# A change to a kernel

A Trainium2 kernel in raw Bass. Each change is traced through the code before it is run; then its result is given, and at the end why.

## The inputs

From the reference program:

~~~python
kernel_name = 'mk_flamingo_gated_d4_seqx_r4_757df6'
~~~

The reference program's inputs, by name, type and shape:

~~~text
x: float32 [4, 512, 512]
itok_BxS_13_99985: int32 [4, 512]
ctx_2048: float32 [4, 512, 512]
mask_BxS2_ik0: int32 [4, 512]
g_xattn: float32 [4]
g_ffn: float32 [4]
L0_ffn_W_up: float32 [2048, 512]
L0_ffn_W_gate: float32 [2048, 512]
L0_ffn_W_down: float32 [512, 2048]
L1_xattn_Wq: float32 [512, 512]
L1_xattn_bq: float32 [512]
L1_xattn_Wkv: float32 [512, 1024]
L1_xattn_bkv: float32 [1024]
L1_xattn_Wp: float32 [512, 512]
L1_xattn_bp: float32 [512]
L1_ffn_w_gate: float32 [2048, 512]
L1_ffn_w_up: float32 [2048, 512]
L1_ffn_w_down: float32 [512, 2048]
L1_ffn_ln_weight: float32 [2048]
L2_xattn_Wq: float32 [512, 512]
L2_xattn_bq: float32 [512]
L2_xattn_Wk: float32 [512, 512]
L2_xattn_bk: float32 [512]
L2_xattn_Wv: float32 [512, 512]
L2_xattn_bv: float32 [512]
L2_xattn_Wo: float32 [512, 512]
L2_xattn_bo: float32 [512]
L2_xattn_ln_gamma: float32 [512]
L2_xattn_ln_beta: float32 [512]
L2_xattn_residual_scale: float32 []
L2_ffn_w_fc: float32 [2048, 512]
L2_ffn_w_proj: float32 [512, 2048]
L3_ffn_weight: float32 [512, 512]
L3_ffn_bias: float32 [512]
~~~

## The kernel

This version passes the check below. Parts that the changes do not touch are left out, as marked.

~~~python
from collections import namedtuple
from contextlib import ExitStack, contextmanager
import concourse.bass as bass
from concourse import mybir
ALU = mybir.AluOpType
ACT = mybir.ActivationFunctionType
F32 = mybir.dt.float32
F16 = mybir.dt.float16
I32 = mybir.dt.int32
I16 = mybir.dt.int16
AX = mybir.AxisListType
RADD = bass.bass_isa.ReduceOp.add
RMAX = bass.bass_isa.ReduceOp.max
P = 128
D = 512
DC = D // P
N = 2048
T = N // P
B = 4
GT = 512
G = N // GT
TG = GT // P
# ... lines 23 to 56 left out
def stage(k, *names):
    k.blocks += 1
    sems = [k.nc.alloc_semaphore(f"{n}_{k.blocks}") for n in names]
# ... lines 60 to 65 left out
        s.block = ctx.enter_context(k.nc.Block())
        yield s
    k.nc.clear_and_free_semaphores(sems)
    k.nc.all_engine_barrier()
@contextmanager
def memory(k):
    with ExitStack() as ctx:
        k.stages += 1
# ... lines 74 to 79 stand in the diff
        def _(sp):
            sp.dma_start(k.gate[:, 0:4], k.i.g_xattn.partition_broadcast(P)).then_inc(s.gates_loaded, 16)
            sp.dma_start(k.gate[:, 4:8], k.i.g_ffn.partition_broadcast(P)).then_inc(s.gates_loaded, 16)
        @s.block.gpsimd
        def _(pool):
            pool.memset(k.ident32[:], 0.0).then_inc(s.ident_step, 1)
            pool.wait_ge(s.ident_step, 1)
            pool.affine_select(out=k.ident32[:], in_=k.ident32[:], compare_op=ALU.not_equal, fill=1.0,
                               base=0, pattern=[[-1, P]], channel_multiplier=1).then_inc(s.ident_step, 1)
            pool.wait_ge(s.ident_step, 2)
            pool.tensor_copy(k.ident[:], k.ident32[:])
        @s.block.scalar
        def _(act):
            act.wait_ge(s.gates_loaded, 32)
            act.activation(k.gate[:], k.gate[:], ACT.Tanh)
# ... lines 95 to 105 left out
    dve.tensor_scalar(s.var[:], k.mv[:, :, 1], LN_EPS, None, ALU.add).then_inc(s.var_ready, 1)
    dve.wait_ge(s.rstd_ready, 2)
def layernorm_root(k, s, pool):
    pool.memset(s.power[:], -0.5).then_inc(s.rstd_ready, 1)
# ... lines 110 to 116 stand in the diff
        loaded = s[:R]
        layernorm_buffers(k, s)
        rows = s.sb("rows", [P, R, D], F32)
        parts = s.sb("parts", [P, R, 2, D], F16)
        normalise = source is None and tiles is None
        def row(i, u):
            return rows[:, u, :] if tiles is None else tiles[:, :, R * i + u, :]
        def part(u, l):
            return parts[:, u, l, :] if tiles is None else parts[:, u, l, :].rearrange("p (h d) -> p h d", d=HD)
        if source is not None:
            rows_of = source.rearrange("(t p) d -> p t d", p=P)
            @s.block.sync
            def _(sp):
                if load_x:
                    sp.dma_start(k.x[:], k.x_in.rearrange("(t p) d -> p t d", p=P)).then_inc(s.x_loaded, 16)
                with sp.Fori(0, T // R) as i:
                    for u in range(R):
# ... lines 134 to 141 stand in the diff
                for u in range(R):
                    if source is not None:
                        act.wait_ge(loaded[u], 16 * i + 16)
                    elif tiles is None:
                        act.wait_ge(s.rows_ready, R * i + u + 1)
                    act.wait_ge(s.copied, R * i + u + 1)
                    act.activation(part(u, 0), row(i, u), ACT.Copy).then_inc(s.hi_ready, 1)
        @s.block.gpsimd
        def _(pool):
            if normalise:
                layernorm_root(k, s, pool)
            with pool.Fori(0, T // R) as i:
                for u in range(R):
                    pool.wait_ge(s.hi_ready, R * i + u + 1)
                    if tiles is not None:
                        pool.wait_ge(s.ready, 1)
                    pool.tensor_tensor(part(u, 1), row(i, u), part(u, 0), ALU.subtract).then_inc(s.parts_ready, 1)
        @s.block.tensor
        def _(pe):
            with pe.Fori(0, T // R) as i:
                for u in range(R):
                    pe.wait_ge(s.parts_ready, R * i + u + 1)
                    pe.wait_ge(s.copied, R * i + u + 1)
                    for m in range(2 * DC):
                        t = pe.transpose(k.ps16[:, u, cols(m, P)], parts[:, u, m // DC, cols(m % DC, P)],
                                         k.ident[:])
                    t.then_inc(s.turned, 1)
# ... lines 169 to 191 left out
            turn_of(T // R - 1, False)
def experts(k, hT, cT):
    UNITS = E * (D // P)
    LAG = 2
# ... lines 196 to 202 stand in the diff
        masked = s.sb("masked", [P, A, GT], F32)
        prod = s.sb("prod", [P, A, GT], F32)
        hid = s.sb("hid", [P, Q, 2, GT], F16)
        @s.block.sync
# ... lines 207 to 212 stand in the diff
                def up(n):
                    e, f = n // DC, n % DC
                    pe.wait_ge(s.prod_ready, UNITS * g + max(n - A + 1, 0))
                    for m, (lw, lx) in enumerate(PARTS):
                        for c in range(DC):
                            i = pe.matmul(k.ps[:, n % A, :], cT[:, lw, c, e * D + f * P:e * D + (f + 1) * P],
                                          hT[:, lx, c, bass.ds(g * GT, GT)], start=(m == c == 0),
                                          stop=(m == 2 and c == DC - 1))
                    i.then_inc(s.a_ready, 1)
                def down(n):
                    e, f = n // DC, n % DC
                    if n == 0:
                        pe.wait_ge(s.y_used, TG * g)
                    pe.wait_ge(s.hid_ready, UNITS * g + n + 1)
                    for t in range(TG):
                        for m, (lh, lw) in enumerate(PARTS):
                            i = pe.matmul(k.ps[:, YB + t, :], hid[:, n % Q, lh, cols(t, P)],
                                          cT[:, lw, f, cols(e, D)], start=(n == m == 0),
                                          stop=(n == UNITS - 1 and m == 2))
                    i.then_inc(s.hid_used, 1)
# ... lines 233 to 239 left out
        def _(act):
            with act.Fori(0, G) as g:
                def hi(n):
                    act.wait_ge(s.prod_ready, UNITS * g + n + 1)
                    act.wait_ge(s.hid_used, UNITS * g + max(n - Q + 1, 0))
# ... lines 245 to 252 left out
        def _(pool):
            with pool.Fori(0, G) as g:
                for n in range(UNITS):
                    if n == 0:
                        pool.wait_ge(s.masks_ready, g + 1)
                    pool.wait_ge(s.silu_ready, UNITS * g + n + 1)
                    pool.tensor_tensor(masked[:, n % A, :], silu[:, n % A, :],
                                       mask[:, n // DC, :], ALU.mult).then_inc(s.masked_ready, 1)
        @s.block.vector
        def _(dve):
            v = Steps(dve, s.mask_steps)
            dve.wait_ge(s.ids_loaded, 16)
            with v.loop(G, E + 1) as g:
                for e in range(1, E):
                    v.done(dve.tensor_scalar(mask[:, e, :], ids[:, bass.ds(g * GT, GT)],
# ... lines 268 to 270 left out
                dve.tensor_tensor(mask[:, 2, :], mask[:, 2, :], mask[:, 3, :],
                                  ALU.subtract).then_inc(s.masks_ready, 1)
# ... lines 273 to 283 left out
                dve.wait_ge(s.hid_used, UNITS * (g + 1))
                for t in range(TG):
                    x = k.x[:, TG * g + t, :]
                    dve.scalar_tensor_tensor(x, k.ps[:, YB + t, :], k.gate[:, 0:1], x, ALU.mult,
                                             ALU.add).then_inc(s.y_used, 1)
# ... lines 289 to 295 left out
def load_next(sp, s, following):
    if following is not None:
        w, nat = following
        S = w.shape[0] * w.shape[1] // P // SLAB
        load_slabs(sp, nat, w, [s.next_loaded] * S)
        sp.wait_ge(s.next_loaded, 16 * S)
def ternary_weights(k, w, out, scale, floor, add, nat, here, following=None):
# ... lines 303 to 305 left out
    S = R * width // SLAB
    with stage(k, *(f"slab{j}_loaded" for j in range(S)), "next_loaded", "vsteps", "sum_ready", "total_ready", "slab_ready", "turned", "copied") as s:
        loaded = s[:S]
        if nat is None:
# ... lines 310 to 321 left out
        def _(sp):
            if not here:
                load_slabs(sp, nat, w, loaded)
            load_next(sp, s, following)
        @s.block.gpsimd
        def _(pool):
            pool.wait_ge(s.sum_ready, 1)
            pool.partition_all_reduce(total[:], sums[:], P, RADD).then_inc(s.total_ready, 1)
# ... lines 330 to 351 left out
        def _(pe):
            for b in range(0, len(blocks), BANK):
                pe.wait_ge(s.slab_ready, (b + BANK) * P // SLAB if (b + BANK) * P % SLAB == 0
                           else (b + BANK) * P // SLAB + 1)
                if b >= 4 * BANK:
                    pe.wait_ge(s.copied, b // BANK - 3)
                for m in range(BANK):
                    t = pe.transpose(k.ps16[:, b // BANK % 4, cols(m, P)], tern[:, cols(b + m, P)], k.ident[:])
                t.then_inc(s.turned, 1)
# ... lines 361 to 373 left out
def ternary_ffn(k, hT, w, scale, factor):
    LAG, Q = 2, 4
    YB = 4
    with stage(k, "ug_ready", "silu_ready", "prod_ready", "hi_ready", "hid_ready",
               "hid_used", "y_used") as s:
        silu = s.sb("silu", [P, 3, GT], F32)
        prod = s.sb("prod", [P, 3, GT], F32)
        hid = s.sb("hid", [P, Q, 2, GT], F16)
        @s.block.tensor
        def _(pe):
            with pe.Fori(0, G) as g:
                def up(n):
                    pe.wait_ge(s.silu_ready, FC * g + max(n - 1, 0))
                    pe.wait_ge(s.prod_ready, FC * g + max(n - 1, 0))
                    for j, wt in enumerate((w.up, w.gate)):
                        for l in range(2):
                            for c in range(DC):
                                i = pe.matmul(k.ps[:, 2 * (n % 2) + j, :], wt[:, c, cols(n, P)],
                                              hT[:, l, c, bass.ds(g * GT, GT)], start=(l == c == 0),
                                              stop=(l == 1 and c == DC - 1))
                    i.then_inc(s.ug_ready, 1)
                def down(n):
                    if n == 0:
                        pe.wait_ge(s.y_used, TG * g)
# ... lines 398 to 402 left out
                    i.then_inc(s.hid_used, 1)
# ... lines 404 to 410 left out
        def _(act):
            with act.Fori(0, G) as g:
                def hi(n):
                    act.wait_ge(s.prod_ready, FC * g + n + 1)
                    act.wait_ge(s.hid_used, FC * g + max(n - Q + 1, 0))
# ... lines 416 to 424 left out
        def _(dve):
            with dve.Fori(0, G) as g:
# ... lines 427 to 435 left out
                        lo(n - 1)
                lo(FC - 1)
                dve.wait_ge(s.hid_used, FC * (g + 1))
                for t in range(TG):
# ... lines 440 to 446 stand in the diff
        nat = s.sb("nat", [P, C, width], F32)
        @s.block.sync
# ... lines 449 to 454 stand in the diff
            for c in range(C):
                if row_factor is not None:
                    act.activation(nat[:, c, :], nat[:, c, :], ACT.Copy,
                                   scale=row_factor[:, c:c + 1]).then_inc(s.scaled, 1)
                    act.wait_ge(s.scaled, c + 1)
                act.activation(out[:, 0, c, :], nat[:, c, :], ACT.Copy).then_inc(s.hi_ready, 1)
        @s.block.vector
        def _(dve):
# ... lines 463 to 469 stand in the diff
        bias_bc = s.sb("bias_bc", [P, D], F32)
        rows = s.sb("rows", [P, 2, D], F32)
        scaled = s.sb("scaled", [P, 2, D], F32)
        f16 = s.sb("f16", [P, 2, L, D], F16)
# ... lines 474 to 477 left out
        def _(sp):
            sp.dma_start(bias_bc[:], bias.partition_broadcast(P)).then_inc(s.bias_loaded, 16)
        @s.block.tensor
        def _(pe):
            pe.nop().then_inc(s.turned, 1)
            def project(t, u):
                pe.wait_ge(s.biased, max(t - 1, 0) if isinstance(t, int) else t - 1)
                for m, (lx, lw) in enumerate(PARTS):
                    for c in range(DC):
                        i = pe.matmul(k.ps[:, u, :], src[:, lx, c, bass.ds(t * P, P)], w[:, lw, c, :],
                                      start=(m == c == 0), stop=(m == 2 and c == DC - 1))
                i.then_inc(s.projected, 1)
            def turn(t, u):
                pe.wait_ge(s.parts_ready, t + 1)
                pe.wait_ge(s.copied, max(t - 1, 0) if isinstance(t, int) else t - 1)
# ... lines 493 to 508 stand in the diff
        def _(dve):
            v = Steps(dve, s.vsteps)
            dve.wait_ge(s.bias_loaded, 16)
            with v.loop(T // 2, 10) as i:
                for u in range(2):
# ... lines 514 to 522 left out
                    if sq is not None:
                        dve.tensor_copy(sq[:, t, :], step[:, u, :])
# ... lines 525 to 553 left out
        def _(act):
            out = ints if parts is None else parts
# ... lines 556 to 577 left out
def quantised_values(k, cT, w, bias, values, sv):
    with stage(k, "bias_loaded", "vsteps", "projected", "biased", "numbers_ready", "turned", "copied") as s:
        bias_c = s.sb("bias_c", [P, DC], F32)
        vT = s.sb("vT", [P, DC, N], F32)
        numbers = s.sb("numbers", [P, 2, N], F16)
        inv = s.sb("inv", [P, DC], F32)
        @s.block.sync
        def _(sp):
            sp.dma_start(bias_c[:], bias.rearrange("(c p) -> p c", p=P),
                         allow_slow_non_contiguous=True).then_inc(s.bias_loaded, 16)
        @s.block.tensor
        def _(pe):
            for n in range(DC * G):
                o, g = n // G, n % G
                if n >= 4:
                    pe.wait_ge(s.biased, n - 3)
                for m, (lw, lx) in enumerate(PARTS):
                    for c in range(DC):
                        i = pe.matmul(k.ps[:, n % 4, :], w[:, lw, c, D + o * P:D + (o + 1) * P],
                                      cT[:, lx, c, cols(g, GT)], start=(m == c == 0), stop=(m == 2 and c == DC - 1))
# ... lines 598 to 609 left out
        def _(act):
            act.wait_ge(s.bias_loaded, 16)
            for n in range(DC * G):
                o, g = n // G, n % G
                act.wait_ge(s.projected, n + 1)
                act.activation(vT[:, o, cols(g, GT)], k.ps[:, n % 4, :], ACT.Identity,
                               bias=bias_c[:, o:o + 1]).then_inc(s.biased, 1)
# ... lines 617 to 622 left out
        def _(dve):
            v = Steps(dve, s.vsteps)
            for o in range(DC):
                dve.wait_ge(s.biased, G * (o + 1))
# ... lines 627 to 634 left out
def attention_quantised(k, qT, sq, kT, values, o):
    LN255 = 5.541263545158426
    HALF = N // 2
# ... lines 638 to 641 left out
    with stage(k, "loaded0", "loaded1", "loaded2", "padded", "scored", "shift_ready", "exp_ready", "vsteps", "psteps",
# ... lines 643 to 645 left out
        qs = s.sb("qs", [P, R, N], F16)
        ks = s.sb("ks", [P, R, N], F16)
        prob = s.sb("prob", [P, R, N], I16)
# ... lines 649 to 664 left out
        def _(sp):
            for head in range(H):
                c, a, b = head // 4, head % 4, head % R
                if head >= R:
                    sp.wait_ge(s.scored, 2 * T * (head - R + 1))
                for l in range(2):
                    sp.dma_start(qs[cols(l, HD), b, :], qT[cols(a, HD), c, :]).then_inc(loaded[b], 16)
                    sp.dma_start(ks[cols(l, HD), b, :], kT[cols(a, HD), l, c, :]).then_inc(loaded[b], 16)
        @s.block.gpsimd
        def _(pool):
# ... lines 675 to 684 left out
            for head in range(H):
# ... lines 686 to 688 left out
                tiles = cols(head, T)
                v.done(pool.tensor_tensor(sums[:, tiles], z[:, 0, tiles], z[:, 1, tiles], ALU.add))
                v.done(pool.tensor_tensor(sums[:, tiles], sums[:, tiles], minus_one[:].broadcast_to([P, T]), ALU.pow))
                v.done(pool.tensor_tensor(o[:, head, :, :], o[:, head, :, :],
                                          sums[:, tiles].unsqueeze(2).broadcast_to([P, T, HD]), ALU.mult))
        @s.block.tensor
        def _(pe):
# ... lines 696 to 717 left out
            def tile(n, u, next1, next2, mix_before=None):
                if next2 is not None:
                    score_for_top(n + 2, (0, 1), *next2)
                pe.wait_ge(s.exp_ready, 2 * n + 1)
                if next1 is not None:
# ... lines 723 to 725 left out
                if mix_before is not None:
                    mix(*mix_before)
                if next2 is not None:
                    score_for_top(n + 2, (2, 3), *next2)
                pe.wait_ge(s.exp_ready, 2 * n + 2)
                if next1 is not None:
# ... lines 732 to 764 left out
        def _(act):
            act.preload_act_table(ACT.Exp)
            def exp(n, u, half):
                act.wait_ge(s.scored, 2 * n + half + 1)
                act.activation(prob[:, u, cols(half, HALF)], pair(half).rearrange("p m n -> p (m n)"), ACT.Exp,
                               bias=shift[:, u:u + 1], scale=sq[:, bass.ds(n, 1)],
# ... lines 771 to 789 left out
        def _(dve):
# ... lines 791 to 798 left out
            def shift_of(n, u):
                v.catch_up()
                dve.tensor_scalar(shift[:, u:u + 1], ntop[:], sq[:, bass.ds(n, 1)], LN255, ALU.mult,
# ... lines 802 to 837 left out
def project_and_add(k, src, w, bias, gate):
    with stage(k, "bias_loaded", "bias_scaled", "bias_added", "projected", "added") as s:
        bias_bc = s.sb("bias_bc", [P, D], F32)
        @s.block.sync
        def _(sp):
            sp.dma_start(bias_bc[:], bias.partition_broadcast(P)).then_inc(s.bias_loaded, 16)
        @s.block.tensor
        def _(pe):
            with pe.Fori(0, T // 4) as i:
                for u in range(4):
                    pe.wait_ge(s.added, 4 * i + u + 1)
                    for m, (lx, lw) in enumerate(PARTS):
                        for c in range(DC):
                            j = pe.matmul(k.ps[:, u, :], src[:, lx, c, bass.ds((4 * i + u) * P, P)], w[:, lw, c, :],
                                          start=(m == c == 0), stop=(m == 2 and c == DC - 1))
                    j.then_inc(s.projected, 1)
        @s.block.scalar
        def _(act):
            act.wait_ge(s.bias_loaded, 16)
            act.activation(bias_bc[:], bias_bc[:], ACT.Copy, scale=k.gate[:, gate:gate + 1]).then_inc(s.bias_scaled, 1)
        @s.block.gpsimd
        def _(pool):
            pool.wait_ge(s.bias_scaled, 1)
            for t in range(T):
                pool.tensor_tensor(k.x[:, t, :], k.x[:, t, :], bias_bc[:], ALU.add).then_inc(s.bias_added, 1)
        @s.block.vector
        def _(dve):
            dve.nop().then_inc(s.added, 4)
            with dve.Fori(0, T // 4) as i:
                for u in range(4):
                    x = k.x[:, 4 * i + u, :]
                    dve.wait_ge(s.projected, 4 * i + u + 1)
                    dve.wait_ge(s.bias_added, 4 * i + u + 1)
                    dve.scalar_tensor_tensor(x, k.ps[:, u, :], k.gate[:, gate:gate + 1], x, ALU.mult,
                                             ALU.add).then_inc(s.added, 1)
# ... lines 873 to 882 left out
        def _(pool):
            layernorm_root(k, s, pool)
# ... lines 885 to 910 left out
        def _(pe):
            pe.nop().then_inc(s.turned, 1)
            with pe.Fori(0, T // R) as i:
                for u in range(R):
                    pe.wait_ge(s.numbers_ready, R * i + u + 1)
                    pe.wait_ge(s.copied, R * i + u + 1)
                    for c in range(DC):
                        j = pe.transpose(k.ps16[:, u, cols(c, P)], numbers[:, u, cols(c, P)], k.ident[:])
                    j.then_inc(s.turned, 1)
        @s.block.scalar
        def _(act):
            act.nop().then_inc(s.copied, R)
            with act.Fori(0, T // R) as i:
                for u in range(R):
                    act.wait_ge(s.turned, R * i + u + 2)
                    act.activation(out[:, :, bass.ds((R * i + u) * P, P)],
                                   k.ps16[:, u, 0:D].rearrange("p (c n) -> p c n", c=DC),
                                   ACT.Copy).then_inc(s.copied, 1)
def bit_ffn(k, xT, step, w, scale, gate):
    FW = 512
    NF = F // FW
    with stage(k, "lnw_loaded", "power_ready", "vsteps", "scales_ready", "ug_ready", "silu_ready", "hid_ready", "square_ready",
               "weighted", "rstd_ready", "var_ready", "numbers_ready", "turned", "copied", "y_ready", "y_used") as s:
# ... lines 934 to 955 left out
        def _(sp):
            sp.dma_start(lnw[:], k.i.L1_ffn_ln_weight.partition_broadcast(P)).then_inc(s.lnw_loaded, 16)
        def all_tiles(engine, v, per, first, step_of):
# ... lines 959 to 961 left out
            with engine.Fori(0, T // 2 - 2) if v is None else v.loop(T // 2 - 2, 2 * per) as i:
# ... lines 963 to 967 left out
        def _(pe):
# ... lines 969 to 977 left out
            def down(t, u):
                pe.wait_ge(s.y_used, t + 1)
# ... lines 980 to 1037 left out
        def _(dve):
# ... lines 1039 to 1047 left out
            def add(t, u):
                dve.wait_ge(s.y_ready, t + 1)
                x = k.x[:, bass.ds(t, 1), :].squeeze(1)
                dve.scalar_tensor_tensor(x, k.ps[:, 6 + u, :], ysc[:, u:u + 1], x, ALU.mult, ALU.add).then_inc(s.y_used, 1)
# ... lines 1052 to 1085 left out
            v.done(dve.tensor_scalar(out_scale[:], scale[:, 2:3], k.gate[:, gate:gate + 1], 1.0 / 127.0,
                                     ALU.mult, ALU.mult))
            dve.wait_ge(s.scales_ready, 1)
            dve.nop().then_inc(s.numbers_ready, 2)
            dve.nop().then_inc(s.y_used, 2)
# ... lines 1091 to 1097 stand in the diff
        @s.block.sync
        def _(sp):
            sp.dma_start(bias_c[:], bias.rearrange("(c p) -> p c", p=P),
                         allow_slow_non_contiguous=True).then_inc(s.bias_loaded, 16)
# ... lines 1102 to 1107 stand in the diff
                        for c in range(DC):
                            i = pe.matmul(k.ps[:, o, :], wT[:, lw, c, cols(o, P)],
                                          src[:, lx, c, bass.ds(g * GT, GT)], start=(m == c == 0),
                                          stop=(m == 2 and c == DC - 1))
                    i.then_inc(s.projected, 1)
        @s.block.scalar
        def _(act):
            act.nop().then_inc(s.biased, DC)
            act.wait_ge(s.bias_loaded, 16)
            with act.Fori(0, G) as g:
                for o in range(DC):
                    act.wait_ge(s.lo_ready, DC * g + o + 1)
                    act.wait_ge(s.projected, DC * g + o + 1)
                    act.activation(rows[:, o, :], k.ps[:, o, :], ACT.Identity,
                                   bias=bias_c[:, o:o + 1]).then_inc(s.biased, 1)
                for o in range(DC):
                    act.wait_ge(s.biased, DC * g + o + 1 + DC)
                    act.activation(parts[:, 0, o, bass.ds(g * GT, GT)], rows[:, o, :], ACT.Copy).then_inc(s.hi_ready, 1)
        @s.block.vector
        def _(dve):
            dve.nop().then_inc(s.lo_ready, DC)
            with dve.Fori(0, G) as g:
                for o in range(DC):
                    dve.wait_ge(s.hi_ready, DC * g + o + 1)
                    out = parts[:, 1, o, bass.ds(g * GT, GT)]
                    dve.tensor_tensor(out, rows[:, o, :], parts[:, 0, o, bass.ds(g * GT, GT)],
                                      ALU.subtract).then_inc(s.lo_ready, 1)
def value_projection(k, src, wT, bias, values):
    with stage(k, "bias_loaded", "projected", "added") as s:
        bias_bc = s.sb("bias_bc", [P, D], F32)
        @s.block.sync
        def _(sp):
            sp.dma_start(bias_bc[:], bias.partition_broadcast(P)).then_inc(s.bias_loaded, 16)
        @s.block.tensor
        def _(pe):
            with pe.Fori(0, T // 4) as i:
                for u in range(4):
                    pe.wait_ge(s.added, 4 * i + u + 1)
                    for m, (lx, lw) in enumerate(PARTS):
                        for c in range(DC):
                            j = pe.matmul(k.ps[:, u, :], src[:, lx, c, bass.ds((4 * i + u) * P, P)], wT[:, lw, c, :],
                                          start=(m == c == 0), stop=(m == 2 and c == DC - 1))
                    j.then_inc(s.projected, 1)
        @s.block.vector
        def _(dve):
            dve.nop().then_inc(s.added, 4)
            dve.wait_ge(s.bias_loaded, 16)
            with dve.Fori(0, T // 4) as i:
                for u in range(4):
                    dve.wait_ge(s.projected, 4 * i + u + 1)
                    dve.tensor_tensor(values[:, 4 * i + u, :, :], k.ps[:, u, :].rearrange("p (h d) -> p h d", d=HD),
                                      bias_bc[:].rearrange("p (h d) -> p h d", d=HD), ALU.add).then_inc(s.added, 1)
STACK = ((0, 0), (0, 1), (1, 0), (1, 1))
def load_stack(sp, s, loaded, qs, ks, qT, kT, per_head, head):
# ... lines 1162 to 1164 left out
    for r, (lq, lk) in enumerate(STACK):
        sp.dma_start(qs[cols(r, HD), b, :], qT[cols(a, HD), lq, c, :]).then_inc(loaded[b], 16)
        sp.dma_start(ks[cols(r, HD), b, :], kT[cols(a, HD), lk, c, :]).then_inc(loaded[b], 16)
def load_stacks(sp, s, loaded, qs, ks, qT, kT, per_head):
    for head in range(H):
        load_stack(sp, s, loaded, qs, ks, qT, kT, per_head, head)
def attention_clipped(k, qT, kT, values):
    SCALE = float(HD) ** -0.5
    S = D
    KT = S // P
    with stage(k, "even_loaded", "odd_loaded", "mask_loaded", "mask_ready", "scored", "clipped", "exp_ready", "mixed", "vsteps",
# ... lines 1176 to 1179 left out
        qs = s.sb("qs", [P, 2, N], F16)
        ks = s.sb("ks", [P, 2, N], F16)
# ... lines 1182 to 1191 left out
        parts = s.sb("parts", [P, 2, 2, S], F16)
        @s.block.sync
        def _(sp):
            sp.dma_start(mask_i[:], k.i.mask_BxS2_ik0.rearrange("b (t p) -> p (b t)", p=P),
                         allow_slow_non_contiguous=True).then_inc(s.mask_loaded, 16)
            def store(head):
                sp.wait_ge(s.lo_ready, head + 1)
                for b in range(B):
                    sp.dma_start(qT[cols(head % 4, HD), :, head // 4, b * S:(b + 1) * S],
                                 parts[cols(b, HD), head % 2, :, :]).then_inc(stored[head % 2], 16)
            for head in range(H):
                load_stack(sp, s, loaded, qs, ks, qT, kT, B * KT, head)
# ... lines 1204 to 1210 left out
        def _(pe):
            pe.nop().then_inc(s.mixed, 2)
            def item(head, a, b, following):
                n = B * head + b
                for t in range(KT):
                    pe.wait_ge(s.clipped, KT * n + t + 1)
                    if following is not None:
# ... lines 1218 to 1242 left out
        def _(act):
# ... lines 1244 to 1246 left out
            def exps(n, b):
                for t in range(KT):
                    act.wait_ge(s.clipped, KT * n + t + 1)
                    act.activation(prob[:, b % 2, t, :], prob[:, b % 2, t, :], ACT.Exp,
                                   bias=mbias[:, b * KT + t:b * KT + t + 1],
# ... lines 1252 to 1258 left out
            def hi(head, parity, buffer_free):
                act.wait_ge(stored[parity], buffer_free)
                act.wait_ge(s.divided, head + 3)
                act.activation(parts[:, parity, 0, :], out[:], ACT.Copy).then_inc(s.hi_ready, 1)
            def one_head(head, parity, parts_free=None, last=False):
                for b in range(B):
# ... lines 1265 to 1267 left out
                    if b == 1 and parts_free is not None:
# ... lines 1269 to 1283 left out
        def _(pool):
# ... lines 1285 to 1297 left out
            def lo(head):
                pool.wait_ge(s.hi_ready, head + 1)
                pool.tensor_tensor(parts[:, head % 2, 1, :], out[:], parts[:, head % 2, 0, :],
# ... lines 1301 to 1360 left out
def project_normalise_add(k, src, wT, gate):
    R = 4
    with stage(k, "loaded", "scaled", "beta_added", "projected", "biased", "vsteps", "var_ready", "rstd_ready",
# ... lines 1364 to 1377 left out
        def _(sp):
            sp.dma_start(rs[:], k.i.L2_xattn_residual_scale.partition_broadcast(P)).then_inc(s.loaded, 16)
            sp.dma_start(bo[:], k.i.L2_xattn_bo.partition_broadcast(P)).then_inc(s.loaded, 16)
            sp.dma_start(gamma[:], k.i.L2_xattn_ln_gamma.partition_broadcast(P)).then_inc(s.loaded, 16)
            sp.dma_start(beta[:], k.i.L2_xattn_ln_beta.partition_broadcast(P)).then_inc(s.loaded, 16)
        @s.block.tensor
        def _(pe):
            with pe.Fori(0, T // R) as i:
                for u in range(R):
                    pe.wait_ge(s.biased, R * i + u + 1)
                    for m, (lx, lw) in enumerate(PARTS):
                        for c in range(DC):
                            j = pe.matmul(k.ps[:, u, :], src[:, lx, c, bass.ds((R * i + u) * P, P)], wT[:, lw, c, :],
                                          start=(m == c == 0), stop=(m == 2 and c == DC - 1))
                    j.then_inc(s.projected, 1)
        @s.block.scalar
        def _(act):
            act.wait_ge(s.loaded, 64)
            act.activation(gamma[:], gamma[:], ACT.Copy, scale=k.gate[:, gate:gate + 1]).then_inc(s.scaled, 1)
            act.activation(beta[:], beta[:], ACT.Copy, scale=k.gate[:, gate:gate + 1]).then_inc(s.scaled, 1)
# ... lines 1398 to 1445 left out
def quantised_weights(k, w, out, scale, kind, nat=None, here=False, following=None):
    rows, width = w.shape
    R, C = rows // P, width // P
    S = R * width // SLAB
    BANK = 8
    with stage(k, *(f"slab{j}_loaded" for j in range(S)), "next_loaded", "vsteps", "max_ready", "total_ready", "slab_ready", "turned", "copied") as s:
        loaded = s[:S]
        if nat is None:
# ... lines 1454 to 1462 left out
        def _(sp):
            if not here:
                load_slabs(sp, nat, w, loaded)
            load_next(sp, s, following)
        if kind == "fp8":
            @s.block.gpsimd
            def _(pool):
                pool.wait_ge(s.max_ready, 1)
                pool.partition_all_reduce(total[:], top[:], P, RMAX).then_inc(s.total_ready, 1)
# ... lines 1472 to 1504 left out
        def _(pe):
            for b in range(0, len(blocks), BANK):
                pe.wait_ge(s.slab_ready, -(-(b + BANK) * P // SLAB))
                if b >= 4 * BANK:
                    pe.wait_ge(s.copied, b // BANK - 3)
                for m in range(BANK):
                    t = pe.transpose(k.ps16[:, b // BANK % 4, cols(m, P)], numbers[:, cols(b + m, P)], k.ident[:])
                t.then_inc(s.turned, 1)
# ... lines 1513 to 1539 left out
        def _(pool):
            layernorm_root(k, s, pool)
            pool.wait_ge(s.max_ready, 1)
            pool.partition_all_reduce(total[:], top[:], P, RMAX).then_inc(s.total_ready, 1)
# ... lines 1544 to 1569 left out
        def _(pe):
            pe.nop().then_inc(s.turned, 1)
            with pe.Fori(0, T // R) as i:
                for u in range(R):
                    pe.wait_ge(s.numbers_ready, R * i + u + 1)
                    pe.wait_ge(s.copied, R * i + u + 1)
                    for c in range(DC):
                        j = pe.transpose(k.ps16[:, u, cols(c, P)], numbers[:, u, cols(c, P)], k.ident[:])
                    j.then_inc(s.turned, 1)
        @s.block.scalar
        def _(act):
            act.nop().then_inc(s.copied, R)
            with act.Fori(0, T // R) as i:
                for u in range(R):
                    act.wait_ge(s.turned, R * i + u + 2)
                    act.activation(out[:, :, bass.ds((R * i + u) * P, P)],
                                   k.ps16[:, u, 0:D].rearrange("p (c n) -> p c n", c=DC),
                                   ACT.Copy).then_inc(s.copied, 1)
def fp8_ffn(k, xT, wfc, wproj, sx, sfc, sproj, gate):
    with stage(k, "vsteps", "first_ready", "first_used", "max_ready", "total_ready", "scale_ready", "root_ready",
               "power_ready", "a_ready", "relu_ready", "square_ready", "magic_ready", "sum_ready", "hid_ready",
               "hid_used", "y_used") as s:
        A, Q, LAG, YB = 4, 4, 3, 4
        tops = s.sb("tops", [P, G * FC], F32)
# ... lines 1594 to 1600 left out
        relu = s.sb("relu", [P, A, GT], F32)
        y = s.sb("y", [P, A, GT], F32)
        bits = s.sb("bits", [P, A, GT], F32)
        summed = s.sb("summed", [P, A, GT], F32)
        hid = s.sb("hid", [P, Q, GT], F16)
        @s.block.tensor
        def _(pe):
            def up(g, n, bank):
                for c in range(DC):
                    i = pe.matmul(k.ps[:, bank, :], wfc[:, c, cols(n, P)], xT[:, c, bass.ds(g * GT, GT)],
                                  start=(c == 0), stop=(c == DC - 1))
                return i
            with pe.Fori(0, G) as g:
# ... lines 1614 to 1616 left out
            pe.wait_ge(s.first_used, G * FC)
            with pe.Fori(0, G) as g:
                def down(n):
                    if n == 0:
                        pe.wait_ge(s.y_used, TG * g)
# ... lines 1622 to 1625 left out
                    i.then_inc(s.hid_used, 1)
# ... lines 1627 to 1634 left out
        def _(act):
            act.preload_act_table(ACT.Square)
            act.wait_ge(s.root_ready, 1)
            with act.Fori(0, G) as g:
# ... lines 1639 to 1646 left out
        def _(pool):
# ... lines 1648 to 1655 left out
            with pool.Fori(0, G) as g:
# ... lines 1657 to 1662 left out
        def _(dve):
            v = Steps(dve, s.vsteps)
            with dve.Fori(0, G) as g:
# ... lines 1666 to 1669 left out
            dve.wait_ge(s.first_used, G * FC)
# ... lines 1671 to 1680 left out
            with v.loop(G, FC) as g:
# ... lines 1682 to 1687 left out
                def finish(n):
                    dve.wait_ge(s.hid_used, FC * g + max(n - Q + 1, 0))
# ... lines 1690 to 1697 left out
                dve.wait_ge(s.hid_used, FC * (g + 1))
                for t in range(TG):
                    x = k.x[:, TG * g + t, :]
                    dve.scalar_tensor_tensor(x, k.ps[:, YB + t, :], factor[:, 0:1], x, ALU.mult,
                                             ALU.add).then_inc(s.y_used, 1)
def attention_causal(k, qT, kT, ctx, gate):
# ... lines 1704 to 1706 left out
    S = D
    KT = S // P
# ... lines 1709 to 1711 left out
    with stage(k, "loaded0", "loaded1", "loaded2", "loaded3", "shifted0", "shifted1", "shifted2", "shifted3",
# ... lines 1713 to 1717 left out
        qs = s.sb("qs", [P, R, N], F16)
        ks = s.sb("ks", [P, R, N], F16)
# ... lines 1720 to 1734 left out
        def _(sp):
            def load(head):
                c, a, r = head // 4, head % 4, head % R
                if head >= R:
                    sp.wait_ge(s.scored, 3 * B * (head - R + 1))
# ... lines 1740 to 1745 stand in the diff
            load(2)
            sp.wait_ge(s.rows_cleared, 3)
            for head in range(H):
                for b in range(B):
# ... lines 1750 to 1785 left out
        def _(pe):
# ... lines 1787 to 1826 left out
            def one_head(head, r, loads, finish, last=False):
                pe.wait_ge(s.values_ready, head + 1)
                for b in range(B):
# ... lines 1830 to 1839 left out
                    elif not last:
# ... lines 1841 to 1863 left out
        def _(act):
# ... lines 1865 to 1887 left out
            def one_head(head, parity, first=False, last=False):
                for b in range(B):
# ... lines 1890 to 1892 left out
                    elif not first:
# ... lines 1894 to 1987 left out
def int8_linear(k, xT, step, w, wscale, bias, gate):
    with stage(k, "bias_loaded", "bias_scaled", "bias_added", "spread", "scale_ready", "projected", "scaled",
# ... lines 1990 to 1995 left out
        def _(sp):
            sp.dma_start(bias_bc[:], bias.partition_broadcast(P)).then_inc(s.bias_loaded, 16)
            out = k.x_out.rearrange("(t p) d -> p t d", p=P)
            for t in range(0, T, 4):
                sp.wait_ge(s.x_ready, t + 4 + 1)
                sp.dma_start(out[:, t:t + 4, :], k.x[:, t:t + 4, :]).then_inc(s.stored, 16)
            sp.wait_ge(s.stored, 16 * T // 4)
# ... lines 2003 to 2016 left out
        def _(act):
            act.wait_ge(s.bias_loaded, 16)
            act.activation(bias_bc[:], bias_bc[:], ACT.Copy, scale=k.gate[:, gate:gate + 1]).then_inc(s.bias_scaled, 1)
        @s.block.gpsimd
        def _(pool):
            pool.wait_ge(s.bias_scaled, 1)
            for t in range(T):
                pool.tensor_tensor(k.x[:, t, :], k.x[:, t, :], bias_bc[:], ALU.add).then_inc(s.bias_added, 1)
# ... lines 2025 to 2049 left out
        def _(dve):
            dve.tensor_tensor(out, k.gate[:, gate:gate + 1], scale, ALU.mult)
def gated_layers(nc, inputs, out):
    k = Core(nc, inputs)
    k.x_in = inputs.x.rearrange("b s d -> (b s) d")
    k.ctx_in = inputs.ctx_2048.rearrange("b s d -> (b s) d")
    k.x_out = out.rearrange("b s d -> (b s) d")
    with ExitStack() as ctx:
# ... lines 2058 to 2060 left out
        k.mv = sb("mv", [P, T, 2], F32)
        k.rstd = sb("rstd", [P, T], F32)
        k.gate = sb("gate", [P, 8], F32)
        k.ident32 = sb("ident32", [P, P], F32)
        k.ident = sb("ident", [P, P], F16)
# ... lines 2066 to 2071 stand in the diff
            f(k)
def layer0_xattn(k):
    with memory(k) as sb:
        cT = sb("cT", [P, 2, DC, N], F16)
        hT = sb("hT", [P, 2, DC, N], F16)
        transposed_parts(k, cT, k.ctx_in, load_x=True)
        transposed_parts(k, hT)
        experts(k, hT, cT)
def layer0_ffn(k):
    with memory(k) as sb:
# ... lines 2082 to 2091 left out
        hT = sb("hT", [P, 2, DC, N], F16)
        transposed_parts(k, hT)
        ternary_ffn(k, hT, w, k.scale, factor[:])
def layer1_xattn(k):
    with memory(k) as sb:
        qT = sb("qT", [P, DC, N], F16)
        kT = sb("kT", [P, 2, DC, N], F16)
        values = sb("values", [P, T, D], F16)
        sq = sb("sq", [P, H * T], F32)
        sv = sb("sv", [P, DC], F32)
        scale = float(HD) ** -0.5
# ... lines 2103 to 2111 stand in the diff
            hT = sb2("hT", [P, 2, DC, N], F16)
            split_weights(k, k.i.L1_xattn_Wq, wq)
            transposed_parts(k, hT)
            quantised_heads(k, hT, wq, k.i.L1_xattn_bq, scale, sq=sq[:].rearrange("p (h t) -> p t h", t=T), ints=qT)
        o = sb("o", [P, H, T, HD], F32)
        attention_quantised(k, qT, sq, kT, values, o)
        with memory(k) as sb2:
            wp = sb2("wp", [P, 2, DC, D], F16)
            oT = sb2("oT", [P, 2, DC, N], F16)
            split_weights(k, k.i.L1_xattn_Wp, wp, row_factor=sv)
            transposed_parts(k, oT, tiles=o)
            project_and_add(k, oT, wp, k.i.L1_xattn_bp, 1)
def layer1_ffn(k):
    with memory(k) as sb:
        w = Weights(up=sb("w_up", [P, DC, F], F16), gate=sb("w_gate", [P, DC, F], F16),
                    down=sb("w_down", [P, FC, D], F16))
        xT = sb("xT", [P, DC, N], F16)
# ... lines 2129 to 2137 left out
def layer2_xattn(k):
    with memory(k) as sb:
        qT = sb("qT", [P, 2, DC, N], F16)
        kT = sb("kT", [P, 2, DC, N], F16)
        values = sb("values", [P, T, H, HD], F32)
# ... lines 2143 to 2151 stand in the diff
            transposed_parts(k, wT, k.i.L2_xattn_Wq, T=D // P)
            transposed_projection(k, sT, wT, k.i.L2_xattn_bq, qT)
        attention_clipped(k, qT, kT, values)
        wT = sb("wT", [P, 2, DC, D], F16)
        transposed_parts(k, wT, k.i.L2_xattn_Wo, T=D // P)
        project_normalise_add(k, qT, wT, 2)
def layer2_ffn(k):
    with memory(k) as sb:
        wfc = sb("wfc", [P, DC, F], F16)
        wproj = sb("wproj", [P, FC, D], F16)
        xT = sb("xT", [P, DC, N], F16)
# ... lines 2163 to 2167 left out
        fp8_rows(k, xT, k.scale[:, 2:3])
        fp8_ffn(k, xT, wfc, wproj, k.scale[:, 2:3], k.scale[:, 0:1], k.scale[:, 1:2], 6)
def layer3_xattn(k):
    with memory(k) as sb:
# ... lines 2172 to 2179 stand in the diff
        xT = sb("xT", [P, DC, N], F16)
        w = sb("w", [P, DC, D], F16)
        step = sb("step", [P, T], F32)
        wscale = sb("wscale", [P, DC], F32)
# ... lines 2184 to 2186 left out
_INS = ['x', 'itok_BxS_13_99985', 'ctx_2048', 'mask_BxS2_ik0', 'g_xattn', 'g_ffn',
        'L0_ffn_W_up', 'L0_ffn_W_gate', 'L0_ffn_W_down',
        'L1_xattn_Wq', 'L1_xattn_bq', 'L1_xattn_Wkv', 'L1_xattn_bkv', 'L1_xattn_Wp', 'L1_xattn_bp',
        'L1_ffn_w_gate', 'L1_ffn_w_up', 'L1_ffn_w_down', 'L1_ffn_ln_weight',
        'L2_xattn_Wq', 'L2_xattn_bq', 'L2_xattn_Wk', 'L2_xattn_bk', 'L2_xattn_Wv', 'L2_xattn_bv',
        'L2_xattn_Wo', 'L2_xattn_bo', 'L2_xattn_ln_gamma', 'L2_xattn_ln_beta', 'L2_xattn_residual_scale',
        'L2_ffn_w_fc', 'L2_ffn_w_proj', 'L3_ffn_weight', 'L3_ffn_bias']
def kernel(**inputs):
# ... lines 2195 to 2199 left out
    for name in _INS:
        a = _np.ascontiguousarray(inputs[name])
        arrays[f"in_{name}"] = a
        aps[name] = nc.dram_tensor(f"in_{name}", a.shape, mybir.dt.from_np(a.dtype), kind="ExternalInput").ap()
    out = nc.dram_tensor("out_x", inputs["x"].shape, F32, kind="ExternalOutput").ap()
# ... lines 2205 to 2207 left out
~~~

## The check

Each version is built for the chip and then run in the instruction-level simulator with its race detector on. The run must end, and the outputs must be finite and agree with the reference within bounds. A version can fail by a data race, a semaphore race, a deadlock, NaN or inf, wrong values, a read of memory that it has not written, or a refusal by the build. The simulator fills memory that was never written with NaN and refuses most reads of bytes that still belong to an earlier tile.

## Change 1, to the kernel above

~~~diff
--- before.py
+++ after.py
@@ -74,6 +74,15 @@
         yield lambda name, shape, dt: ctx.enter_context(k.nc.sbuf_tensor(f"m{k.stages}_{name}", shape, dt))
 def cols(i, n):
     return slice(i * n, (i + 1) * n)
+CHUNK = 2 * P
+def load_context(k, sp, out):
+    k.context_loads += 1
+    for j in range(N // CHUNK):
+        sp.dma_start(out[:, :, :, cols(j, CHUNK)],
+                     k.context_parts.rearrange("p (l c n) -> p l c n", l=2, c=DC)[:, :, :, cols(j, CHUNK)]
+                     ).then_inc(k.context_loaded, 16)
+def context_at(k, chunks):
+    return 16 * (N // CHUNK * (k.context_loads - 1) + chunks)
 def setup(k):
     with stage(k, "gates_loaded", "ident_step", "consts_ready") as s:
         @s.block.sync
@@ -110,7 +119,7 @@
     pool.wait_ge(s.rstd_ready, 1)
     pool.wait_ge(s.var_ready, 1)
     pool.tensor_tensor(k.rstd[:], s.var[:], s.power[:], ALU.pow).then_inc(s.rstd_ready, 1)
-def transposed_parts(k, out, source=None, tiles=None, T=T, load_x=False):
+def transposed_parts(k, out, source=None, tiles=None, T=T, load_x=False, context=None):
     R = 4
     with stage(k, "loaded0", "loaded1", "loaded2", "loaded3", "x_loaded", "stats_ready", "var_ready", "rstd_ready", "rows_ready", "hi_ready", "parts_ready", "turned",
                "copied", "ready") as s:
@@ -134,8 +143,14 @@
                         sp.wait_ge(s.copied, R * i + u + 1)
                         sp.dma_start(rows[:, u, :], rows_of[:, bass.ds(R * i + u, 1), :].squeeze(1)
                                      ).then_inc(loaded[u], 16)
+                if context is not None:
+                    load_context(k, sp, context)
                 if load_x:
                     sp.wait_ge(s.x_loaded, 16)
+        elif context is not None:
+            @s.block.sync
+            def _(sp):
+                load_context(k, sp, context)
         @s.block.scalar
         def _(act):
             with act.Fori(0, T // R) as i:
@@ -196,7 +211,7 @@
     A, Q = 3, 4
     YB = 4
     with stage(k, "a_ready", "silu_ready", "masked_ready", "prod_ready", "hi_ready", "hid_ready",
-               "hid_used", "y_used", "ids_loaded", "mask_steps", "masks_ready") as s:
+               "hid_used", "y_used", "ids_loaded", "context_stored", "mask_steps", "masks_ready") as s:
         ids = s.sb("ids", [P, N], I32)
         mask = s.sb("mask", [P, E, GT], F16)
         silu = s.sb("silu", [P, A, GT], F32)
@@ -207,6 +222,8 @@
         def _(sp):
             sp.dma_start(ids[:], k.i.itok_BxS_13_99985.rearrange("b s -> (b s)").partition_broadcast(P)
                          ).then_inc(s.ids_loaded, 16)
+            sp.dma_start(k.context_parts, cT[:].rearrange("p l c n -> p (l c n)")).then_inc(s.context_stored, 16)
+            sp.wait_ge(s.context_stored, 16)
         @s.block.tensor
         def _(pe):
             with pe.Fori(0, G) as g:
@@ -440,7 +457,7 @@
                     x = k.x[:, TG * g + t, :]
                     dve.scalar_tensor_tensor(x, k.ps[:, YB + t, :], factor, x, ALU.mult,
                                              ALU.add).then_inc(s.y_used, 1)
-def split_weights(k, w, out, row_factor=None):
+def split_weights(k, w, out, row_factor=None, context=None):
     with stage(k, "w_loaded", "scaled", "hi_ready") as s:
         rows, width = w.shape
         C = rows // P
@@ -449,6 +466,8 @@
         def _(sp):
             for c in range(C):
                 sp.dma_start(nat[:, c, :], w.rearrange("(c p) n -> p c n", p=P)[:, c, :]).then_inc(s.w_loaded, 16)
+            if context is not None:
+                load_context(k, sp, context)
         @s.block.scalar
         def _(act):
             act.wait_ge(s.w_loaded, 16 * C)
@@ -463,7 +482,7 @@
             for c in range(C):
                 dve.wait_ge(s.hi_ready, c + 1)
                 dve.tensor_tensor(out[:, 1, c, :], nat[:, c, :], out[:, 0, c, :], ALU.subtract)
-def quantised_heads(k, src, w, bias, scale, sq=None, ints=None, parts=None):
+def quantised_heads(k, src, w, bias, scale, sq=None, ints=None, parts=None, context=False):
     L = 1 if parts is None else 2
     with stage(k, "bias_loaded", "vsteps", "projected", "biased", "rows_ready", "rows_used", "hi_ready", "parts_ready", "turned",
                "copied") as s:
@@ -493,16 +512,20 @@
                 for m in range(L * DC):
                     i = pe.transpose(k.ps16[:, 2 + u, cols(m, P)], f16[:, u, m // DC, cols(m % DC, P)], k.ident[:])
                 i.then_inc(s.turned, 1)
-            def two_tiles(t):
+            def two_tiles(t, i):
+                if context:
+                    pe.wait_ge(k.context_loaded, context_at(k, i + 1))
                 project(t, 0)
                 turn(t - 2, 0)
                 project(t + 1, 1)
                 turn(t - 1, 1)
+            if context:
+                pe.wait_ge(k.context_loaded, context_at(k, 1))
             project(0, 0)
             project(1, 1)
-            two_tiles(2)
+            two_tiles(2, 1)
             with pe.Fori(2, T // 2) as i:
-                two_tiles(2 * i)
+                two_tiles(2 * i, i)
             turn(T - 2, 0)
             turn(T - 1, 1)
         @s.block.vector
@@ -1091,7 +1114,7 @@
             all_tiles(dve, v, 11, lambda: up(0, 0), step_of)
             add(T - 2, 0)
             add(T - 1, 1)
-def transposed_projection(k, src, wT, bias, parts):
+def transposed_projection(k, src, wT, bias, parts, context=False):
     with stage(k, "bias_loaded", "projected", "biased", "hi_ready", "lo_ready") as s:
         bias_c = s.sb("bias_c", [P, DC], F32)
         rows = s.sb("rows", [P, 4, GT], F32)
@@ -1102,6 +1125,8 @@
         @s.block.tensor
         def _(pe):
             with pe.Fori(0, G) as g:
+                if context:
+                    pe.wait_ge(k.context_loaded, context_at(k, 2 * g + 2))
                 for o in range(DC):
                     pe.wait_ge(s.biased, DC * g + o + 1)
                     for m, (lw, lx) in enumerate(PARTS):
@@ -1740,6 +1765,7 @@
                 for m, (lq, lk) in enumerate(((0, 0), (1, 0), (0, 1))):
                     sp.dma_start(qs[cols(m, HD), r, :], qT[cols(a, HD), lq, c, :]).then_inc(loaded[r], 16)
                     sp.dma_start(ks[cols(m, HD), r, :], kT[cols(a, HD), lk, c, :]).then_inc(loaded[r], 16)
+            sp.wait_ge(k.context_loaded, context_at(k, N // CHUNK))
             load(0)
             sp.dma_start(ctx[:], k.ctx_in.rearrange("(t p) d -> p t d", p=P)).then_inc(s.ctx_loaded, 16)
             load(1)
@@ -2066,6 +2092,8 @@
         k.scale = sb("scale", [P, 8], F32)
         k.ps = ctx.enter_context(nc.psum_tensor("ps", [P, 8, 512], F32))
         k.ps16 = k.ps[:].bitcast(F16)
+        k.context_parts = nc.dram_tensor("context_parts", (P, 2 * DC * N), F16).ap()
+        k.context_loaded, k.context_loads = nc.alloc_semaphore("context_loaded"), 0
         setup(k)
         run = [layer0_xattn, layer0_ffn, layer1_xattn, layer1_ffn, layer2_xattn, layer2_ffn, layer3_xattn, layer3_ffn]
         for f in run:
@@ -2103,9 +2131,8 @@
         with memory(k) as sb2:
             wkv = sb2("wkv", [P, 2, DC, 2 * D], F16)
             cT = sb2("cT", [P, 2, DC, N], F16)
-            transposed_parts(k, cT, k.ctx_in)
-            split_weights(k, k.i.L1_xattn_Wkv, wkv)
-            quantised_heads(k, cT, wkv[:, :, :, 0:D], k.i.L1_xattn_bkv[0:D], 1.0, parts=kT)
+            split_weights(k, k.i.L1_xattn_Wkv, wkv, context=cT)
+            quantised_heads(k, cT, wkv[:, :, :, 0:D], k.i.L1_xattn_bkv[0:D], 1.0, parts=kT, context=True)
             quantised_values(k, cT, wkv, k.i.L1_xattn_bkv[D:2 * D], values, sv)
         with memory(k) as sb2:
             wq = sb2("wq", [P, 2, DC, D], F16)
@@ -2143,9 +2170,8 @@
         with memory(k) as sb2:
             wT = sb2("wT", [P, 2, DC, D], F16)
             sT = sb2("sT", [P, 2, DC, N], F16)
-            transposed_parts(k, sT, k.ctx_in)
-            transposed_parts(k, wT, k.i.L2_xattn_Wk, T=D // P)
-            transposed_projection(k, sT, wT, k.i.L2_xattn_bk, kT)
+            transposed_parts(k, wT, k.i.L2_xattn_Wk, T=D // P, context=sT)
+            transposed_projection(k, sT, wT, k.i.L2_xattn_bk, kT, context=True)
             transposed_parts(k, wT, k.i.L2_xattn_Wv, T=D // P)
             value_projection(k, sT, wT, k.i.L2_xattn_bv, values)
             transposed_parts(k, sT)
@@ -2172,8 +2198,7 @@
         qT = sb("qT", [P, 2, DC, N], F16)
         kT = sb("kT", [P, 2, DC, N], F16)
         ctx = sb("ctx", [P, T, D], F32)
-        transposed_parts(k, kT, k.ctx_in)
-        transposed_parts(k, qT)
+        transposed_parts(k, qT, context=kT)
         attention_causal(k, qT, kT, ctx, 3)
 def layer3_ffn(k):
     with memory(k) as sb:
~~~

### Trace

1. Hunks in diff order, alterations only.
   - Helpers: `CHUNK = 2 * P` = 256 columns. `load_context` issues N // CHUNK = 8 DMAs from `k.context_parts` (DRAM) into a `[P, 2, DC, N]` fp16 tile. Each adds 16 to `k.context_loaded`. `context_at` computes the threshold.
   - `transposed_parts`: new `context` argument. The loads go at the end of the SP body, or in a new SP body when `source` is None.
   - `experts`: new semaphore `context_stored`, and one SP store of `cT` to DRAM with a wait for 16.
   - `split_weights`: new `context` argument, with loads after the weight loads.
   - `quantised_heads`: PE waits on `context_loaded` in `two_tiles` and before `project(0, 0)`.
   - `transposed_projection`: a PE wait per g.
   - `attention_causal`: an SP wait for the full count before `load(0)`.
   - `gated_layers`: the DRAM tensor of shape `(P, 2 * DC * N)`, the semaphore, and a counter starting at 0.
   - Layers 1, 2 and 3: three context transposes are removed and replaced by context loads.

2. Does the saved copy hold the right bytes? The store `sp.dma_start(k.context_parts, cT[:].rearrange("p l c n -> p (l c n)"))` sits in `experts`. That runs after `transposed_parts(k, cT, k.ctx_in, load_x=True)` and one further stage, each ended by `k.all_engine_barrier()`. A row is 2 * 4 * 2048 = 16384 fp16 on each side, so the shapes agree. Meanwhile PE only reads `cT`, so there is no write against the store. `sp.wait_ge(s.context_stored, 16)` waits for the full increment of that one DMA before SP leaves the stage, so later loads read landed DRAM. The DRAM side closes.

3. Are the load operands legal? Each chunk has destination `out[:, :, :, cols(j, 256)]`, that is [128, 2, 4, 256], and the source view uses the same `(l c n)` order. Partitions come from dim 0 only, and the innermost run is 256 fp16 = 512 contiguous bytes. No cast takes place, so the SP queue is allowed. No engine other than DMA touches the DRAM tensor. Closed.

4. Is the counter right at build time? In layer 1, `split_weights(..., context=cT)` makes `context_loads` 1 before `quantised_heads` is traced. Thresholds there are 16 * (0 + chunks). Layer 2 makes it 2 before `transposed_projection`, giving 16 * (8 + chunks). Layer 3 makes it 3 before `attention_causal`, whose threshold is 16 * (16 + 8) = 384. The semaphore is not in any stage list, so `clear_and_free_semaphores(sems)` does not reset it. Totals are 128, 256 and 384, so every threshold is reachable. No wait starves.

5. Do chunk indices cover what PE reads? In `quantised_heads`, `project(t, u)` reads columns t * 128 to t * 128 + 127.
   - First: `context_at(k, 1)` = 16 for tiles 0 and 1, columns 0–255, chunk 0.
   - Next: `two_tiles(2, 1)` waits for 32, for tiles 2 and 3, chunk 1.
   - Middle: i = 4 waits for 80, for tiles 8 and 9, chunk 4.
   - Last: i = 7 waits for 128, for tiles 14 and 15, chunk 7.
   
   In `transposed_projection`, g reads columns 512g to 512g + 511. It waits for 16 * (8 + 2g + 2): 160, 192, 224, 256, for chunks up to 1, 3, 5, 7. The arithmetic would be exact if chunks landed one after another.

6. Does anything make them land one after another? The loop is `for j in range(N // CHUNK): sp.dma_start(...).then_inc(k.context_loaded, 16)`, with no wait between iterations. All eight DMAs can be in flight at once on the same semaphore. The end of `split_weights` does not wait for them either: the added SP lines end with `load_context(k, sp, context)`, and the printed stage end shows no wait on `k.context_loaded`. So PE can reach `pe.wait_ge(k.context_loaded, context_at(k, 1))` while several are outstanding.

7. What does the value 16 then mean? The Trainium skill (DMA page) says a DMA's 16 comes from up to 16 engines that finish independently, and that with two DMAs in flight on one semaphore a wait for the first one's count can pass early, filled by the later one's increments. Each chunk has 128 partitions as its slowest dim on both sides, so k = 16. For example, engines 0–14 may post chunk 0 while engine 0 also posts chunk 1: that is 16 increments with engine 15's partitions of chunk 0 still stale. The same page says completion is not FIFO per issuing engine. The wait for 16 can therefore be met by different increments, and the matmul read of `cT[:, lx, c, 0:128]` is not ordered behind the write of chunk 0.

8. Could an earlier wait on PE close it? PE enters `quantised_heads` after a barrier. `split_weights` waits `act.wait_ge(s.w_loaded, 16 * C)` only for the weights, whose increments go to another semaphore. Being issued earlier gives no completion order for the context chunks. In `quantised_heads` PE passes no wait on `s.biased`, `s.parts_ready` or `s.copied` for a count above 0 ahead of the waits for 16 and 32, so none of them covers the loads there. The question stays open and becomes a finding. The same holds for 32 in layer 1 and for 160 and 192 in layer 2.

9. Contrast with shared semaphores in the printed kernel. `w_loaded` is waited only at its total 16 * C, `gates_loaded` only at 32, and `next_loaded` only at 16 * S. The per-row loads use `loaded[u]`, with `sp.wait_ge(s.copied, R * i + u + 1)` gating reuse. Those waits have one possible meaning; the first of the new intermediate thresholds do not.

10. Remaining places.
    - `quantised_values` reads `cT` on PE after PE saw 128, the full total, so it is ordered.
    - `value_projection` follows the full 256 in the same way.
    - `attention_causal` waits for 384 on SP before the `load(0)` that reads `kT`; that total is unambiguous.
    - Load 2 begins only after PE passed 128 and barriers followed, so its increments cannot fill load 1's waits.
    - The chunk DMAs write `cT`, `sT` and `kT`, which stay allocated through their readers; the stages' scratch is separate.
    - No SBUF is added, and three stages vanish together with their own waits.

11. Weighing. Store, shapes, totals and lifetimes close. The one open fault is the partial count on a semaphore shared by eight DMAs in flight, first met at threshold 16 in layer 1. Stale operands would follow only on some schedules. The ambiguous wait is there on every build, and a race detector that does not assume ordered DMA completion should report it. The matching unordered read of `cT` is the same fault seen as a data race. If the detector accepts queue order, the version would pass. The forecast is a semaphore race at the `context_at` waits of `quantised_heads`.

Verdict before the run: it fails with a semaphore race (chance of passing: 20 in 100).

### Result

The version failed with a semaphore race.

~~~text
SemaphoreRace: PE (I-3400) waits for semaphore $100 context_loaded >= 16, which can be met by SP (I-3340) (incremented it to 16) and also by SP (I-3347) (incremented it to 128): on hardware the wait may pass after either.
~~~

## Trying a fix

Steps 6 and 7 found this: PE (I-3400) is the `context_at(k, 1)` wait for 16, and SP (I-3340) and SP (I-3347) are the first and eighth chunk loads. Each chunk needs its own semaphore, in layer 2 too; a register cannot pick one, so those PE loops unroll.

~~~diff
--- before.py
+++ after.py
@@ -81,7 +81,8 @@
         sp.dma_start(out[:, :, :, cols(j, CHUNK)],
                      k.context_parts.rearrange("p (l c n) -> p l c n", l=2, c=DC)[:, :, :, cols(j, CHUNK)]
-                     ).then_inc(k.context_loaded, 16)
-def context_at(k, chunks):
-    return 16 * (N // CHUNK * (k.context_loads - 1) + chunks)
+                     ).then_inc(k.context_loaded[j], 16)
+def wait_context(k, engine, chunks):
+    for j in chunks:
+        engine.wait_ge(k.context_loaded[j], 16 * k.context_loads)
 def setup(k):
     with stage(k, "gates_loaded", "ident_step", "consts_ready") as s:
@@ -515,5 +516,5 @@
             def two_tiles(t, i):
                 if context:
-                    pe.wait_ge(k.context_loaded, context_at(k, i + 1))
+                    wait_context(k, pe, (i,))
                 project(t, 0)
                 turn(t - 2, 0)
@@ -521,10 +522,14 @@
                 turn(t - 1, 1)
             if context:
-                pe.wait_ge(k.context_loaded, context_at(k, 1))
+                wait_context(k, pe, (0,))
             project(0, 0)
             project(1, 1)
             two_tiles(2, 1)
-            with pe.Fori(2, T // 2) as i:
-                two_tiles(2 * i, i)
+            if context:
+                for i in range(2, T // 2):
+                    two_tiles(2 * i, i)
+            else:
+                with pe.Fori(2, T // 2) as i:
+                    two_tiles(2 * i, i)
             turn(T - 2, 0)
             turn(T - 1, 1)
@@ -1125,7 +1130,7 @@
         @s.block.tensor
         def _(pe):
-            with pe.Fori(0, G) as g:
+            def group(g):
                 if context:
-                    pe.wait_ge(k.context_loaded, context_at(k, 2 * g + 2))
+                    wait_context(k, pe, (2 * g, 2 * g + 1))
                 for o in range(DC):
                     pe.wait_ge(s.biased, DC * g + o + 1)
@@ -1136,4 +1141,10 @@
                                           stop=(m == 2 and c == DC - 1))
                     i.then_inc(s.projected, 1)
+            if context:
+                for g in range(G):
+                    group(g)
+            else:
+                with pe.Fori(0, G) as g:
+                    group(g)
         @s.block.scalar
         def _(act):
@@ -1766,5 +1777,5 @@
                     sp.dma_start(qs[cols(m, HD), r, :], qT[cols(a, HD), lq, c, :]).then_inc(loaded[r], 16)
                     sp.dma_start(ks[cols(m, HD), r, :], kT[cols(a, HD), lk, c, :]).then_inc(loaded[r], 16)
-            sp.wait_ge(k.context_loaded, context_at(k, N // CHUNK))
+            wait_context(k, sp, range(N // CHUNK))
             load(0)
             sp.dma_start(ctx[:], k.ctx_in.rearrange("(t p) d -> p t d", p=P)).then_inc(s.ctx_loaded, 16)
@@ -2094,5 +2105,6 @@
         k.ps16 = k.ps[:].bitcast(F16)
         k.context_parts = nc.dram_tensor("context_parts", (P, 2 * DC * N), F16).ap()
-        k.context_loaded, k.context_loads = nc.alloc_semaphore("context_loaded"), 0
+        k.context_loaded = [nc.alloc_semaphore(f"context_loaded{j}") for j in range(N // CHUNK)]
+        k.context_loads = 0
         setup(k)
         run = [layer0_xattn, layer0_ffn, layer1_xattn, layer1_ffn, layer2_xattn, layer2_ffn, layer3_xattn, layer3_ffn]
~~~

Each semaphore now has one DMA in flight, so 16, 32 and 48 have one meaning each. Every chunk is awaited before the next load, with barriers between. Python integers give the unrolled loops the old `biased` and `copied` thresholds. Seven more semaphores stay allocated, which could exhaust those that a kernel can allocate if a left-out stage is large. A second race hidden by the first, across a stage boundary, is the other risk; a pass is likely. Chance of passing: 85 in 100.

The patched version passed the check.

The run confirms that the waits no longer race, that the semaphores fit, and that the first fault hid no second one that the check can find. It was not run on a chip. The patch cures the fault: all eight chunks and their partial overlap stay. It gives up the rolled PE loops for the context stages and holds seven more semaphores. The layer 2 and layer 3 hunks were not tested alone.

## Why change 1 failed

The deciding rule is in the Trainium skill's DMA page: a DMA's sixteen +1 increments come from engines that finish independently, so with several DMAs in flight on one semaphore a partial count names no transfer. Before the change, `loaded[u]` with the `copied` wait kept one row load in flight per semaphore. A chip could be harmed too: the page reports stale reads from such sharing on trn2, and here the matmul could read `cT` early.

The trace in hindsight. The forecast was right, and steps 6 and 7 decided it. The result settles the doubt left open in step 11, whether the checker accepts queue order: for the increments of these eight DMAs on one semaphore it does not. Step 6 speaks only for the printed part of the stage's end, some of whose lines are left out; the message bears it out. Step 8 extends the fault to layer 1's 32 and layer 2's 160 and 192; the message names only the wait for 16, so the run does not show those, and the patched version has none of them.

To carry over. When a change splits one load into several DMAs on a shared semaphore, check each wait below the total: with the DMAs in flight together and no other wait that covers them, only the full total says which bytes have landed, so a part that is consumed early then needs its own semaphore, or the later DMAs must be issued only after its full count has been awaited.
